# A change to a kernel

A Trainium2 kernel in raw Bass. Each change is traced through the code before it is run; then its result is given, and at the end why.

## The inputs

The reference program's inputs, by name, type and shape:

~~~text
x: float32 [3125, 256]
src: int32 [100000]
dst: int32 [100000]
L0_gnn_w_in: float32 [256, 256]
L0_gnn_b_in: float32 [256]
L0_gnn_ln1_g: float32 [2, 256]
L0_gnn_ln1_b: float32 [2, 256]
L0_gnn_ln2_g: float32 [2, 256]
L0_gnn_ln2_b: float32 [2, 256]
L0_gnn_wq: float32 [2, 256, 256]
L0_gnn_bq: float32 [2, 256]
L0_gnn_wk: float32 [2, 256, 256]
L0_gnn_bk: float32 [2, 256]
L0_gnn_wv: float32 [2, 256, 256]
L0_gnn_bv: float32 [2, 256]
L0_gnn_wo: float32 [2, 256, 256]
L0_gnn_bo: float32 [2, 256]
L0_gnn_w1: float32 [2, 256, 1024]
L0_gnn_b1: float32 [2, 1024]
L0_gnn_w2: float32 [2, 1024, 256]
L0_gnn_b2: float32 [2, 256]
L0_ffn_Wr: float32 [256, 8]
L0_ffn_br: float32 [8]
L0_ffn_W1: float32 [8, 256, 512]
L0_ffn_b1: float32 [8, 512]
L0_ffn_W2: float32 [8, 512, 256]
L0_ffn_b2: float32 [8, 256]
L0_ffn_gamma: float32 [256]
L0_ffn_beta: float32 [256]
~~~

## The kernel

This version passes the check below. Parts that the changes do not touch are left out, as marked.

~~~python
from contextlib import ExitStack
import concourse.bass as bass
from concourse import mybir
ALU = mybir.AluOpType
ACT = mybir.ActivationFunctionType
AX = mybir.AxisListType
F32 = mybir.dt.float32
BF16 = mybir.dt.bfloat16
I32 = mybir.dt.int32
U32 = mybir.dt.uint32
N, D, E = 3125, 256, 100000
H, DH = 8, 32
LAYERS, FFN = 2, 1024
NEXP, FE, TOPK = 8, 512, 2
# ... lines 15 to 17 left out
TN = 125
NT = N // TN
BT = 5
NBATCH = NT // BT
BLK = 512
NBLK = -(-E // BLK)
CH = BLK // P
VG = 4
NG = -(-(NBLK + NT - 1) // VG)
NG += -(NG - 2) % 3
NV = NG * VG
GC = VG * CH
NC = NV * CH
HV = NV // 2
LB = NBLK // 2
BIG = 1e30
ROW = 2 * D
WOFF = D - 2 * H
WCOL = D + 2 * H
QC = D + H
# ... lines 38 to 42 left out
def hold(eng, sem, value, passed):
    eng.wait_ge(sem, value)
    eng.sem_inc(passed, 1)
class Steps:
    def __init__(self, sem, base=0):
        self.sem, self.base, self.n = sem, base, 0
    def did(self, ins):
        ins.then_inc(self.sem, 1)
        self.n += 1
        return self.n
    def sync(self, eng, n=None):
        eng.wait_ge(self.sem, self.base + (self.n if n is None else n))
PASSES = {
    "in": ["norm", "turn", "proj", "norm", "turn", "qkv"],
    "mid": ["agg", "turn", "proj", "norm", "turn", "mlp", "norm", "turn", "qkv"],
    "last": ["agg", "turn", "proj", "norm", "turn", "mlp", "norm"],
    "moe": ["take", "turn", "mlp", "norm"],
}
def count(kind, *names):
    return sum(s in names for s in PASSES[kind])
PREP_IND = 16
# ... lines 64 to 70 stand in the diff
        def sb(name, shape, dt=F32):
            return ctx.enter_context(nc.sbuf_tensor(name, shape, dt))
        def sem(name):
            return ctx.enter_context(nc.semaphore(name))
        def scratch(name, shape, dt=F32):
            return nc.dram_tensor(name, shape, dt, kind="Internal").ap()
        src_rows = scratch("src_rows", [NBLK + 1, BLK], I32)
        dst_rows = scratch("dst_rows", [NBLK + 1, BLK], I32)
        key_line = scratch("key_line", [1, NC * P + 2])
        dl_line = scratch("dl_line", [1, NC * P], BF16)
        pen_f = scratch("pen_f", [1, NC * P + P], BF16)
        pen_b = scratch("pen_b", [1, NC * P], BF16)
        kv_table = scratch("kv_table", [N, ROW])
        kv_table2 = scratch("kv_table2", [N, ROW])
        h_dram = scratch("h_dram", [N, D])
        ring = sb("ring", [P, RING])
        acc = sb("acc", [TN, NT * WCOL])
        qs = sb("qs", [TN, NT * 3 * QC], BF16)
# ... lines 89 to 126 left out
        small = sb("small", [P, 64])
        stat = sb("stat", [TN, BT, 6])
        mv = sb("mv", [TN, BT, 2])
        rs = sb("rs", [TN, BT])
        exp_ix = sb("exp_ix", [1, 2], I32)
        o = 0
        def part(n, p=P):
            nonlocal o
            v = ring[0:p, o:o + n]
            o += n
            return v
        up_T = part(FFN // P * BT * TN).rearrange("p (f n) -> p f n", f=FFN // P)
        kv_b = part(BT * ROW, TN).rearrange("p (j c) -> p j c", j=BT)
        tok = part(BT * D, TN).rearrange("p (j c) -> p j c", j=BT)
        tok_T = part(2 * BT * TN).rearrange("p (a n) -> p a n", a=2)
        qf = part(BT * QC, TN).rearrange("p (j c) -> p j c", j=BT)
# ... lines 143 to 148 stand in the diff
        w_down = part(FFN // P * D).rearrange("p (f n) -> p f n", f=FFN // P)
        row_qkv, row_sq, row_down = part(3 * D, 1), part(D, 1), part(D, 1)
        assert o <= RING
        o = 0
        e_i = part(2 * 2 * BLK, HV).rearrange("p (a m e) -> p a m e", a=2, m=2)
        e_src = part(2 * BLK, HV).rearrange("p (m e) -> p m e", m=2)
        e_dst = part(2 * BLK, HV).rearrange("p (m e) -> p m e", m=2)
        e_val = part(2 * BLK, HV).rearrange("p (m e) -> p m e", m=2)
        e_key = part(2 * BLK, HV).rearrange("p (m e) -> p m e", m=2)
        e_dl = part(2 * BLK, HV).rearrange("p (m e) -> p m e", m=2)
        e_prev = part(2 * BLK, HV).rearrange("p (m e) -> p m e", m=2)
        e_next = part(2 * BLK, HV).rearrange("p (m e) -> p m e", m=2)
# ... lines 161 to 171 left out
        bank = [ctx.enter_context(nc.psum_tensor(f"bank{i}", [P, 512], F32)) for i in range(8)]
        b_q, b_ss, b_acc, b_ch, b_p, b_hot = bank[0:2], bank[2], bank[3:5], bank[5], bank[6], bank[7]
        hot_T = b_hot[:, 0:CH * P // 2].bitcast(BF16).rearrange("p (c e) -> p c e", c=CH)
        chunk = ring[:, :].rearrange("p (g c w) -> p g c w", g=SLOTS, c=GC)
        acc_t = acc[:, :].rearrange("p (t w) -> p t w", t=NT)
        iota_v = part(NV)
        ind = part(2 * NV, LB).rearrange("p (a v) -> p a v", a=2)
        assert o <= RING
        S = {n: sem(n) for n in (
            "sp_passed", "pool_passed", "dve_passed", "pool_const", "pads", "edges_in", "edges_copied", "last_in", "prep", "prep_pe", "blocks", "keys", "penalties",
            "prep_done", "edges_over", "rows_in", "lines_out", "lines_in", "turned_rows",
            "w_in_dma", "w_pe", "w_dve", "w_step", "kv_out", "h_out", "out_done", "pass_over",
            "tab0", "tab1", "tab2", "hot_turned", "hot_copied", "onehot", "q_ready", "q_used", "score", "ss_ready", "ss_copied",
            "ch_dve", "ch_pe", "ch_act", "ix_staged", "w_ready", "d_ready", "agg", "agg_used", "edge_step", "route",
# ... lines 186 to 192 stand in the diff
        PASS_NO = {"in": 0, "mid": 1, "last": 2, "moe": 3}
        b2_rows = x_in[0:1, 0:TOPK, :]
        MLP_CUT = ((0, 3 * TN), (3 * TN, 2 * TN))
        def tiles_of(engine, visit, n):
            _, t = nc.values_load_multi_w_load_instructions(
                t_row[0:1, bass.ds(visit, n)], engines=[engine], min_val=0, max_val=NT - 1,
                skip_runtime_bounds_check_because="t_row is a count cut off at NT - 1")
            return t
        def in_slots(eng, group):
            for k in range(SLOTS):
                group(k, k, True)
# ... lines 204 to 218 left out
        vec, ten, sca, gps, syn = nc.vector, nc.tensor, nc.scalar, nc.gpsimd, nc.sync
        @block.sync
        def _(sp):
            sp.dma_start(o_load.bitcast(I32), A["src"].rearrange("(p c) -> p c", p=TN)).then_inc(S["edges_in"], 16)
            sp.dma_start(o_load2.bitcast(I32), A["dst"].rearrange("(p c) -> p c", p=TN)).then_inc(S["edges_in"], 16)
# ... lines 224 to 227 left out
            sp.dma_start(li[LB - 1:LB, 1:2], A["dst"].rearrange("(a e) -> a e", a=1)[:, E - 1:E]).then_inc(S["last_in"], 16)
# ... lines 229 to 239 left out
            sp.dma_start(key_line[:, 0:1], small[0:1, 10:11]).then_inc(S["lines_out"], 16)
            sp.dma_start(key_line[:, NC * P + 1:NC * P + 2], small[0:1, 10:11]).then_inc(S["lines_out"], 16)
# ... lines 242 to 257 left out
            def load_w(kind, layer):
# ... lines 259 to 262 left out
                else:
                    todo += [(w_sq[:, :, :], A["L0_gnn_wo"][layer].rearrange("(a p) n -> p a n", p=P)),
# ... lines 265 to 268 left out
                             (row_down[:, :], A["L0_gnn_b2"][layer:layer + 1, :]),
                             (g_col[:, 2, :], A["L0_gnn_ln2_g"][layer].rearrange("(a p) -> p a", p=P)),
                             (g_col[:, 3, :], A["L0_gnn_ln2_b"][layer].rearrange("(a p) -> p a", p=P))]
                if kind in ("in", "mid"):
                    nl = 0 if kind == "in" else layer + 1
                    for i, n in enumerate("qkv"):
                        todo += [(w_qkv[:, :, i * D:(i + 1) * D], A[f"L0_gnn_w{n}"][nl].rearrange("(a p) n -> p a n", p=P)),
                                 (row_qkv[:, i * D:(i + 1) * D], A[f"L0_gnn_b{n}"][nl:nl + 1, :])]
                    todo += [(g_col[:, 0, :], A["L0_gnn_ln1_g"][nl].rearrange("(a p) -> p a", p=P)),
                             (g_col[:, 1, :], A["L0_gnn_ln1_b"][nl].rearrange("(a p) -> p a", p=P))]
                for o_, i_ in todo:
# ... lines 280 to 294 stand in the diff
                            sp.dma_start(kv_out.rearrange("(t p) c -> p t c", p=TN)[:, bass.ds(it * BT + j, 1), :],
# ... lines 296 to 308 stand in the diff
                        hold(sp, S["agg"], k * VG + (layer * NV - (SLOTS - 1) * VG), S["sp_passed"])
                    t = S[f"tab{slot}"]
                    for hh in range(H):
                        for d, line in ((0, pen_f), (1, pen_b)):
                            sp.dma_start(pens[hh * GC:(hh + 1) * GC, slot, d, :],
                                         line[:, bass.ds(k * (GC * P), GC * P)].rearrange("a (c e) -> (a c) e", e=P)).then_inc(t, 16)
                    sp.dma_start(dt[:, slot, :], dl_line[:, bass.ds(k * (GC * P), GC * P)].to_broadcast([TN, GC * P])).then_inc(t, 16)
                in_slots(sp, group)
            sp.wait_ge(S["prep_done"], 1)
            load_w("in", 0)
            kv_in = kv_out = kv_table
# ... lines 320 to 324 left out
            kv_out = kv_table2
            dense("mid")
            kv_in = kv_table2
# ... lines 328 to 334 left out
            sp.dma_start(w_qkv[:, 0, 0:2 * NEXP].rearrange("p (a n) -> p a n", a=2), A["L0_ffn_Wr"].rearrange("(a p) n -> p a n", p=P)).then_inc(r, 16)
            sp.dma_start(row_qkv[:, 0:NEXP], A["L0_ffn_br"].rearrange("(a n) -> a n", a=1)).then_inc(r, 16)
            sp.dma_start(row_qkv[:, D:2 * D], A["L0_ffn_gamma"].rearrange("(a n) -> a n", a=1)).then_inc(r, 16)
            sp.dma_start(row_qkv[:, 2 * D:3 * D], A["L0_ffn_beta"].rearrange("(a n) -> a n", a=1)).then_inc(r, 16)
            sp.wait_ge(S["chosen"], 1)
            f = FE // P
            for i in range(TOPK):
                ex = sp.value_load(exp_ix[0:1, i:i + 1], min_val=0, max_val=NEXP - 1)
                sp.dma_start(w_up[:, :, i * FE:(i + 1) * FE], A["L0_ffn_W1"].rearrange("x (a p) n -> p (x a) n", p=P)[:, bass.ds(ex * 2, 2), :]).then_inc(r, 16)
                sp.dma_start(up_bias[:, i * f:(i + 1) * f], A["L0_ffn_b1"].rearrange("x (f p) -> p (x f)", p=P)[:, bass.ds(ex * f, f)]).then_inc(r, 16)
                sp.dma_start(w_down[:, i * f:(i + 1) * f, :], A["L0_ffn_W2"].rearrange("x (f p) n -> p (x f) n", p=P)[:, bass.ds(ex * f, f), :]).then_inc(r, 16)
                sp.dma_start(b2_rows[:, i, :], A["L0_ffn_b2"][bass.ds(ex, 1), :]).then_inc(r, 16)
            dense("moe")
        @block.gpsimd
        def _(pool):
            c = S["pool_const"]
            gps.iota(iota_f[:, :], pattern=[[1, P]], base=0, channel_multiplier=0, allow_small_or_imprecise_dtypes=True).then_inc(c, 1)
            gps.iota(iota_p[:, :], pattern=[[0, 1]], base=0, channel_multiplier=1, allow_small_or_imprecise_dtypes=True).then_inc(c, 1)
            gps.iota(iota_v, pattern=[[1, NV]], base=0, channel_multiplier=0, allow_small_or_imprecise_dtypes=True).then_inc(c, 1)
# ... lines 354 to 359 left out
            for a, rows in enumerate((src_rows, dst_rows)):
                for m in range(2):
                    gps.indirect_dma_start(out=e_i[:, a, m, :].bitcast(I32), out_offset=None, in_=rows,
                                           in_offset=bass.IndirectOffsetOnAxis(ap=small[0:HV, 12 + m:13 + m].bitcast(U32), axis=0)).then_inc(S["rows_in"], 16)
            def dense(kind):
                s, n_norm = PS[kind], count(kind, "norm")
                with pool.Fori(0, NBATCH) as it:
                    for k in range(n_norm):
                        hold(pool, s["stat"], it * (n_norm * BT) + (k + 1) * BT, S["pool_passed"])
                        gps.tensor_scalar(rs[:, :], mv[:, :, 1], EPS, 1.0, ALU.add, ALU.mult).then_inc(s["rs_step"], 1)
                        hold(pool, s["rs_step"], it * n_norm + k + 1, S["pool_passed"])
                        gps.tensor_tensor(rs[:, :], rs[:, :], half[0:TN, :], ALU.pow).then_inc(s["rs_ready"], 1)
            def gathers(layer):
                def group(k, slot, first):
                    if not first:
                        hold(pool, S["agg"], k * VG + (layer * NV - (SLOTS - 1) * VG - VG + 1), S["pool_passed"])
                    gps.tensor_copy(stage_ix[:, slot, :], src_ix[:, bass.ds(k * GC, GC)]).then_inc(S["ix_staged"], 1)
                    hold(pool, S["ix_staged"], k + (layer * NG + 1), S["pool_passed"])
                    for cc in range(GC):
                        if cc and cc % CH == 0 and not first:
                            hold(pool, S["agg"], k * VG + (layer * NV - SLOTS * VG + cc // CH + 1), S["pool_passed"])
                        gps.indirect_dma_start(out=chunk[:, slot, cc, :], out_offset=None, in_=table,
                                               in_offset=bass.IndirectOffsetOnAxis(ap=stage_ix[:, slot, cc:cc + 1], axis=0)).then_inc(gath[slot][cc // CH], 16)
                in_slots(pool, group)
            dense("in")
            pool.wait_ge(S["kv_out"], NT * 16)
            pool.wait_ge(S["pass_over"], 1)
            pool.wait_ge(S["h_out"], NBATCH * 16)
# ... lines 388 to 390 left out
            pool.wait_ge(S["kv_out"], 2 * NT * 16)
            pool.wait_ge(S["pass_over"], 2)
            pool.wait_ge(S["h_out"], 2 * NBATCH * 16)
# ... lines 394 to 398 left out
        def _(pe):
# ... lines 400 to 402 left out
            for m in range(2):
                for j in range(2):
                    mm = ten.matmul(bank[1][0:HV, m:m + 1], ind[:, j, m * HV:(m + 1) * HV], ones[0:LB, 0:1], start=(j == 0), stop=(j == 1))
            mm.then_inc(S["prep_pe"], 1)
            pe.wait_ge(S["pool_const"], 5)
            pe.wait_ge(S["penalties"], 1)
            for a, t in enumerate((e_src, e_next)):
                for m in range(2):
                    for j in range(CH):
                        mm = ten.transpose(bank[2 + 2 * a + m][:, j * HV:(j + 1) * HV], t[:, m, j * P:(j + 1) * P], ident[0:HV, 0:HV])
            mm.then_inc(S["turned_rows"], 1)
            ten.transpose(bank[0][0:H, 256:256 + P], lane_h[:, :], ident[:, :]).then_inc(S["turned_rows"], 1)
            def fold(kind):
                pe.wait_ge(S["w_in_dma"], 16 * W_TOTAL[kind])
                mm = None
                if kind in ("in", "mid"):
                    for c0, c1, b in ((0, 512, bank[4]), (512, 768, bank[5])):
                        for a in range(2):
                            mm = ten.matmul(b[0:1, 0:c1 - c0], g_col[:, 1, a:a + 1], w_qkv[:, a, c0:c1], start=(a == 0), stop=(a == 1))
                if kind in ("mid", "last"):
                    for f in range(FFN // P):
                        for a in range(2):
                            mm = ten.matmul(bank[6][:, f:f + 1], w_up[:, a, f * P:(f + 1) * P], g_col[:, 3, a:a + 1], start=(a == 0), stop=(a == 1))
                mm.then_inc(S["w_pe"], 1)
            def dense(kind):
                s = PS[kind]
# ... lines 429 to 434 stand in the diff
                        if stage == "turn":
                            for j in range(BT):
                                pe.wait_ge(s["tok"], it * n_turn + turn + j + 1)
                                if j >= 2:
                                    pe.wait_ge(s["evac"], it * n_turn + turn + j - 1)
                                for a in range(2):
                                    mm = ten.transpose(bank[j % 2][:, a * TN:(a + 1) * TN], tok[:, j, a * P:(a + 1) * P], ident[0:TN, 0:TN])
                                mm.then_inc(s["turned"], 1)
                            turn += BT
# ... lines 444 to 451 stand in the diff
                                    mm = ten.matmul(o_, tok_T[:, a, j * TN:(j + 1) * TN], w_sq[:, a, :], start=False, stop=(a == 1))
                                mm.then_inc(s["mm"], 1)
                            used += BT
                        elif stage == "mlp":
                            pe.wait_ge(s["evac"], it * n_turn + turn)
                            for n in range(n_mlp):
                                f, (c0, cn) = n // 2, MLP_CUT[n % 2]
                                if n >= 4:
                                    pe.wait_ge(s["gelu"], it * n_mlp + n - 3)
                                for a in range(2):
                                    mm = ten.matmul(bank[n % 4][:, 0:cn], w_up[:, a, f * P:(f + 1) * P], tok_T[:, a, c0:c0 + cn], start=(a == 0), stop=(a == 1))
# ... lines 463 to 470 stand in the diff
                                    mm = ten.matmul(o_, up_T[:, f, j * TN:(j + 1) * TN], w_down[:, f, :], start=False, stop=(f == FFN // P - 1))
                                mm.then_inc(s["mm"], 1)
                            used += BT
                        elif stage == "qkv":
                            for j in range(BT):
                                pe.wait_ge(s["evac"], it * n_turn + turn - BT + j + 1)
                                if j >= 2:
                                    pe.wait_ge(s["kvc"], it * BT + j - 1)
                                for c0, c1, b in ((0, 512, bank[4 + 2 * (j % 2)]), (512, 768, bank[5 + 2 * (j % 2)])):
                                    ten.matmul(b[0:TN, 0:c1 - c0], ones[0:1, 0:TN], row_qkv[:, c0:c1], start=True, stop=False)
                                    for a in range(2):
                                        mm = ten.matmul(b[0:TN, 0:c1 - c0], tok_T[:, a, j * TN:(j + 1) * TN], w_qkv[:, a, c0:c1], start=False, stop=(a == 1))
                                mm.then_inc(s["mm"], 1)
            def edges(layer):
                def queries(k, slot, t, pairs, first=False):
# ... lines 486 to 490 left out
                    for b in pairs:
                        if not (first and b < 2):
                            pe.wait_ge(S["q_used"], gk * (GC // 2) + b - 1)
                        for cc in (2 * b, 2 * b + 1):
                            hot = dt[:, slot, cc * P:(cc + 1) * P]
                            for p3 in range(3):
                                mm = ten.matmul(b_q[b % 2][:, cc % 2 * D:(cc % 2 + 1) * D], hot, qs[:, bass.ds(t[b // 2] * (3 * QC) + p3 * QC, D)], start=(p3 == 0), stop=(p3 == 2))
                            for p3 in range(3):
                                mm = ten.matmul(b_ss[:, cc * H:(cc + 1) * H], hot, qs[:, bass.ds(t[b // 2] * (3 * QC) + (p3 * QC + D), H)], start=(p3 == 0), stop=(p3 == 2))
                        mm.then_inc(S["q_ready"], 1)
                def turn_hot(k, slot, v, first):
                    if not (first and v == 0):
                        pe.wait_ge(S["hot_copied"], k * VG + (layer * NV + v))
                    for c4 in range(CH):
                        cc = v * CH + c4
                        mm = ten.transpose(hot_T[:, c4, 0:TN], dt[:, slot, cc * P:(cc + 1) * P], ident_b[0:TN, 0:TN])
                    mm.then_inc(S["hot_turned"], 1)
                def maxima(k, n):
                    pe.wait_ge(S["ch_dve"], (k + layer * NG) * CH_DVE + {1: C_SP, 2: C_ENDS, 3: C_XY}[n])
                    if n == 1:
                        mm = ten.transpose(b_ch[:, 0:P], sp_e[:, :, :].rearrange("p h c -> p (h c)"), ident[:, :])
                    elif n == 2:
                        mm = ten.matmul(b_ch[0:H, 128:160], lane_h[:, :], ends[:, :, :].rearrange("p a c -> p (a c)"), start=True, stop=True)
                    else:
                        mm = ten.matmul(b_ch[:, 160:192], lane_hT[:, :], flows, start=True, stop=True)
                    mm.then_inc(S["ch_pe"], 1)
                def step(k, slot, turn, first, left):
# ... lines 518 to 525 left out
                    def sums(v):
# ... lines 527 to 530 left out
                        for c4 in range(CH):
                            cc = v * CH + c4
                            mm = ten.matmul(b_acc[v % 2][0:TN, 0:WCOL], dhot[:, cc, :], chunk[:, slot, cc, WOFF:ROW], start=(c4 == 0), stop=(c4 == CH - 1))
# ... lines 534 to 582 left out
            for a in range(2):
                for t in range(NT):
                    mm = ten.matmul(bank[0][:, a:a + 1], acc_t[:, t, a * P:(a + 1) * P], ones[0:TN, 0:1], start=(t == 0), stop=(t == NT - 1))
            mm.then_inc(S["route_pe"], 1)
            pe.wait_ge(S["route_dma"], 64)
            pe.wait_ge(S["route"], R_MEAN)
            for a in range(2):
                mm = ten.matmul(bank[1][0:1, 0:NEXP], small[:, a:a + 1], w_qkv[:, 0, a * NEXP:(a + 1) * NEXP], start=(a == 0), stop=(a == 1))
            mm.then_inc(S["route_pe"], 1)
            ten.matmul(bank[7][0:TN, :], ones[0:1, 0:TN], row_qkv[:, D:3 * D], start=True, stop=True).then_inc(S["route_pe"], 1)
            pe.wait_ge(S["route"], R_TOPW)
            ten.matmul(bank[2][:, 0:TOPK], ones[0:1, :], small[0:1, 62:64], start=True, stop=True).then_inc(S["route_pe"], 1)
# ... lines 595 to 597 left out
        def _(act):
            def dense(kind):
                s = PS[kind]
                n_turn, n_mm = count(kind, "turn") * BT, count(kind, "proj", "mlp", "qkv") * BT
                n_mlp = FFN // P * 2
                with act.Fori(0, NBATCH) as it:
                    turn = mm = 0
                    for stage in PASSES[kind]:
                        if stage == "turn":
                            for j in range(BT):
                                act.wait_ge(s["turned"], it * n_turn + turn + j + 1)
                                sca.activation(tok_T[:, :, j * TN:(j + 1) * TN], bank[j % 2][:, 0:2 * TN].rearrange("p (a n) -> p a n", a=2), ACT.Copy).then_inc(s["evac"], 1)
                            turn += BT
                        elif stage == "mlp":
                            for n in range(n_mlp):
                                f, (c0, cn) = n // 2, MLP_CUT[n % 2]
# ... lines 614 to 619 stand in the diff
                                sca.activation(qf[:, j, 0:D], b0[0:TN, 0:D], ACT.Copy)
# ... lines 621 to 630 stand in the diff
                def copy_self(k, slot):
                    act.wait_ge(S["q_ready"], (k + layer * NG) * (GC // 2) + GC // 2)
                    sca.activation(ss_e[:, slot, :, :].rearrange("p h c -> p c h"), b_ss[:, 0:P].rearrange("p (c h) -> p c h", h=H), ACT.Copy).then_inc(S["ss_copied"], 1)
                def step(k, slot, turn, first, left):
                    gk = k + layer * NG
                    def copy_hot(v):
                        act.wait_ge(S["hot_turned"], gk * VG + v + 1)
                        sca.activation(dhot[:, v * CH:(v + 1) * CH, :], hot_T[:, :, 0:TN], ACT.Copy).then_inc(S["hot_copied"], 1)
                    c = S["ch_act"]
                    act.wait_ge(S["ch_dve"], gk * CH_DVE + C_DM)
                    sca.activation(m_new[:, 2:3], m_new[:, 1:2], ACT.Exp).then_inc(c, 1)
                    copy_hot(0)
# ... lines 643 to 647 left out
                    sca.activation(b_p[:, 0:P].rearrange("p (c h) -> p c h", h=H), a0, ACT.Exp).then_inc(c, 1)
                    sca.activation(chunk[:, slot, :, WOFF:WOFF + H], a0, ACT.Exp).then_inc(c, 1)
                    sca.activation(own_e[:, :], arg[:, 1, :], ACT.Exp).then_inc(c, 1)
# ... lines 651 to 661 left out
            for n, (at, i_, w, b_) in enumerate(((R_E1, 8, NEXP, 58), (R_E2, 16, NEXP, 58), (R_E3, 60, TOPK, 58))):
                act.wait_ge(S["route"], at)
                sca.activation(small[0:1, i_:i_ + w], small[0:1, i_:i_ + w], ACT.Exp, bias=small[0:1, b_:b_ + 1]).then_inc(S["route_act"], 1)
            dense("moe")
        @block.vector
        def _(v):
# ... lines 668 to 670 left out
            vec.memset(small[0:1, 10:11], -2.0).then_inc(S["pads"], 1)
# ... lines 672 to 740 left out
            v.sem_inc(S["prep_done"], 1)
            def fold(kind):
# ... lines 743 to 753 left out
                    ws.sync(v)
                    ws.did(ts(row_qkv[:, 0:D], row_qkv[:, 0:D], sc, None, ALU.mult))
                if kind in ("mid", "last"):
                    ws.did(tt(up_bias[:, :], up_bias[:, :], bank[6][:, 0:FFN // P], ALU.add))
                    for a in range(2):
                        ws.did(ts(w_up[:, a, :], w_up[:, a, :], g_col[:, 2, a:a + 1], None, ALU.mult))
                ws.sync(v)
                assert ws.n == W_STEPS[kind], ws.n
                v.sem_inc(S["w_dve"], 1)
            def dense(kind):
                s = PS[kind]
# ... lines 765 to 856 stand in the diff
                es.did(vec.memset(acc[:, :], 0.0))
                es.did(vec.memset(g_run[:, GC:GC + 1], -BIG))
                es.sync(v)
                def onehot(k, slot, turn):
                    v.wait_ge(S[f"tab{slot}"], turn * (17 * 16) + (layer * USES[slot] + 1) * 17 * 16)
                    ts(dt[:, slot, :], dt[:, slot, :], iota_p[0:TN, :], None, ALU.is_equal).then_inc(S["onehot"], 1)
                def scores(k, slot, turn, b):
                    gk = k + layer * NG
                    if b % 2 == 0:
                        v.wait_ge(gath[slot][b // 2], turn * (CH * 16) + (layer * USES[slot] + 1) * CH * 16)
                    v.wait_ge(S["q_ready"], gk * (GC // 2) + b + 1)
                    pair = chunk[:, slot, 2 * b:2 * b + 2, 0:D]
                    tt(pair, pair, b_q[b % 2][:, :].rearrange("p (c w) -> p c w", c=2), ALU.mult).then_inc(S["q_used"], 1)
                    if b % 2:
                        v.wait_ge(S["q_used"], gk * (GC // 2) + b + 1)
                        c0 = 2 * b - 2
                        vec.tensor_reduce(s_e[:, slot, :, c0:c0 + CH].rearrange("p h c -> p c h"),
                                          chunk[:, slot, c0:c0 + CH, 0:D].rearrange("p c (h d) -> p c h d", h=H), AX.X, ALU.add).then_inc(S["score"], 1)
# ... lines 875 to 891 left out
                def over_chunks(k, st):
                    st.sync(v)
                    pe(k, 2)
                    c0 = k * GC
# ... lines 896 to 903 left out
                def step(k, slot, turn, first, left):
# ... lines 905 to 908 left out
                    head = Steps(S["ch_dve"], (gk + 1) * CH_DVE)
# ... lines 910 to 916 left out
                    def weigh(q):
                        val = chunk[:, slot, q * CH:(q + 1) * CH, D:ROW].rearrange("p c (d h) -> p c d h", h=H)
# ... lines 919 to 985 left out
                head = Steps(S["ch_dve"], layer * NG * CH_DVE)
# ... lines 987 to 1067 left out
~~~

## The check

Each version is built for the chip and then run in the instruction-level simulator with its race detector on. The run must end, and the outputs must be finite and agree with the reference within bounds. A version can fail by a data race, a semaphore race, a deadlock, NaN or inf, wrong values, a read of memory that it has not written, or a refusal by the build. The simulator fills memory that was never written with NaN and refuses most reads of bytes that still belong to an earlier tile.

## Change 1, to the kernel above

~~~diff
--- before.py
+++ after.py
@@ -64,7 +64,8 @@
 C_SP, C_ENDS, C_XY, C_DM, C_MU, C_ARG, C_SELF = 1, 5, 8, 10, 18, 21, 23
 R_MEAN, R_E1, R_E2, R_E3, R_TOPW, R_WEIGHTS = 1, 4, 17, 38, 41, 46
 W_STEPS = {"in": 7, "mid": 10, "last": 3}
-D_STEPS = {"in": 21, "mid": 26, "last": 21, "moe": 25}
+H_STEPS = {"in": 5, "mid": 5, "last": 5, "moe": 0}
+D_STEPS = {"in": 19, "mid": 24, "last": 16, "moe": 21}
 def program(nc, A, out):
     ctx = ExitStack()
     with ctx, nc.allow_non_contiguous_dma(reason="index tables and columns of vectors, once"):
@@ -143,6 +144,9 @@
         qr = part(BT * QC, TN).rearrange("p (j c) -> p j c", j=BT)
         x_in = part(BT * D, TN).rearrange("p (j c) -> p j c", j=BT)
         h_b = part(BT * D, TN).rearrange("p (j c) -> p j c", j=BT)
+        own_v = part(BT * D, TN).rearrange("p (j c) -> p j c", j=BT)
+        h_spare = kv_b.rearrange("p j c -> p (j c)")[:, 0:BT * D].rearrange("p (j c) -> p j c", j=BT)
+        h_n = {"mid": x_in, "last": h_spare, "moe": h_spare}
         w_qkv = part(2 * 3 * D).rearrange("p (a n) -> p a n", a=2)
         w_sq = part(2 * D).rearrange("p (a n) -> p a n", a=2)
         w_up = part(2 * FFN).rearrange("p (a n) -> p a n", a=2)
@@ -186,7 +190,7 @@
             "route_dma", "route_pe", "route_act", "chosen")}
         gath = [[sem(f"gath{g}{q}") for q in range(VG)] for g in range(SLOTS)]
         PS = {k: {n: sem(f"{n}_{k}") for n in (
-            "x_in", "stat", "rs_ready", "rs_step", "dve", "tok", "turned", "evac", "mm", "used", "up", "gelu", "qf", "kvc", "cast", "rest", "done")}
+            "x_in", "x_late", "out_free", "head", "stat", "rs_ready", "rs_step", "dve", "tok", "turned", "evac", "mm", "bank_free", "up", "gelu", "kvc", "done")}
             for k in PASSES}
         CH_DVE, CH_PE, CH_ACT = 23, 5, 4
         W_TOTAL = {"in": 10, "mid": 26, "last": 34}
@@ -280,15 +284,28 @@
                     sp.dma_start(o_, i_).then_inc(S["w_in_dma"], 16)
             def dense(kind):
                 s, no = PS[kind], PASS_NO[kind]
-                with sp.Fori(0, NBATCH) as it:
-                    def rows(t, c0=0, c1=None):
-                        return t.rearrange("(t p) c -> p t c", p=TN)[:, bass.ds(it * BT, BT), c0:c1]
-                    if kind in ("in", "last"):
-                        sp.dma_start(x_in[:, :, :], rows(A["x"])).then_inc(s["x_in"], 16)
-                    if kind != "in":
-                        sp.dma_start(h_b[:, :, :], rows(h_dram)).then_inc(s["x_in"], 16)
-                    if kind in ("mid", "last"):
-                        sp.dma_start(kv_b[:, :, D:ROW], rows(kv_in, D, ROW)).then_inc(s["x_in"], 16)
+                n_tok, n_used = count(kind, "turn") * BT, count(kind, "proj", "mlp") * BT
+                def rows(t, it, c0=0, c1=None):
+                    return t.rearrange("(t p) c -> p t c", p=TN)[:, bass.ds(it * BT, BT), c0:c1]
+                def load_x(it):
+                    sp.dma_start(x_in[:, :, :], rows(A["x"], it)).then_inc(s["x_late" if kind == "last" else "x_in"], 16)
+                def load_h(it):
+                    sp.dma_start(h_n[kind][:, :, :], rows(h_dram, it)).then_inc(s["x_in"], 16)
+                def load_v(it):
+                    sp.dma_start(own_v[:, :, :], rows(kv_in, it, D, ROW)).then_inc(s["x_in"], 16)
+                def batch(it, last):
+                    if not last:
+                        if kind == "in":
+                            hold(sp, s["tok"], it * n_tok + BT, S["sp_passed"])
+                            load_x(it + 1)
+                        if kind in ("mid", "last"):
+                            hold(sp, s["tok"], it * n_tok + BT, S["sp_passed"])
+                            load_v(it + 1)
+                            hold(sp, s["bank_free"], it * n_used + BT + 3, S["sp_passed"])
+                            load_h(it + 1)
+                        if kind == "last":
+                            hold(sp, s["stat"], it * (2 * BT) + 2 * BT, S["sp_passed"])
+                            load_x(it + 1)
                     if kind in ("in", "mid"):
                         for j in range(BT):
                             hold(sp, s["kvc"], it * BT + j + 1, S["sp_passed"])
@@ -296,13 +313,25 @@
                                          kv_b[:, j:j + 1, :]).then_inc(S["kv_out"], 16)
                     hold(sp, s["done"], it + 1, S["sp_passed"])
                     if kind == "moe":
-                        sp.dma_start(rows(out), h_b[:, :, :]).then_inc(S["out_done"], 16)
-                        hold(sp, S["out_done"], it * 16 + 16, S["sp_passed"])
+                        sp.dma_start(rows(out, it), h_b[:, :, :]).then_inc(S["out_done"], 16)
+                        if not last:
+                            load_h(it + 1)
+                        hold(sp, S["out_done"], it * 16 + 16, s["out_free"])
                     else:
-                        sp.dma_start(rows(h_dram), h_b[:, :, :]).then_inc(S["h_out"], 16)
-                        hold(sp, S["h_out"], it * 16 + (no * NBATCH + 1) * 16, S["sp_passed"])
-                    if kind in ("in", "mid"):
-                        hold(sp, S["kv_out"], it * (BT * 16) + (no * NBATCH + 1) * BT * 16, S["sp_passed"])
+                        sp.dma_start(rows(h_dram, it), h_b[:, :, :]).then_inc(S["h_out"], 16)
+                        if kind in ("in", "mid"):
+                            hold(sp, S["kv_out"], it * (BT * 16) + (no * NBATCH + 1) * BT * 16, S["sp_passed"])
+                        hold(sp, S["h_out"], it * 16 + (no * NBATCH + 1) * 16, s["out_free"])
+                sp.sem_inc(s["out_free"], 1)
+                if kind in ("mid", "last"):
+                    load_v(0)
+                if kind != "in":
+                    load_h(0)
+                if kind in ("in", "last"):
+                    load_x(0)
+                with sp.Fori(0, NBATCH - 1) as it:
+                    batch(it, False)
+                batch(NBATCH - 1, True)
             def tables(layer):
                 def group(k, slot, first):
                     if not first:
@@ -429,6 +458,7 @@
                 n_turn, n_mm = count(kind, "turn") * BT, count(kind, "proj", "mlp", "qkv") * BT
                 n_used = count(kind, "proj", "mlp") * BT
                 n_mlp = FFN // P * 2
+                FREE = [2, 3, 3, 4, 5]
                 with pe.Fori(0, NBATCH) as it:
                     turn = used = kvc = 0
                     for stage in PASSES[kind]:
@@ -444,8 +474,7 @@
                         elif stage == "proj":
                             for j in range(BT):
                                 pe.wait_ge(s["evac"], it * n_turn + turn - BT + j + 1)
-                                if j >= 3:
-                                    pe.wait_ge(s["used"], it * n_used + used + j - 2)
+                                pe.wait_ge(s["bank_free"], it * n_used + used + FREE[j])
                                 o_ = bank[4 + j % 3][0:TN, 0:D]
                                 ten.matmul(o_, ones[0:1, 0:TN], row_sq[:, :], start=True, stop=False)
                                 for a in range(2):
@@ -463,8 +492,7 @@
                                 mm.then_inc(s["up"], 1)
                             pe.wait_ge(s["gelu"], it * n_mlp + n_mlp)
                             for j in range(BT):
-                                if j >= 3:
-                                    pe.wait_ge(s["used"], it * n_used + used + j - 2)
+                                pe.wait_ge(s["bank_free"], it * n_used + used + FREE[j])
                                 o_ = bank[4 + j % 3][0:TN, 0:D]
                                 ten.matmul(o_, ones[0:1, 0:TN], row_down[:, :], start=True, stop=False)
                                 for f in range(FFN // P):
@@ -614,6 +642,7 @@
                                 act.wait_ge(s["up"], it * n_mlp + n + 1)
                                 sca.activation(up_T[:, f, c0:c0 + cn], bank[n % 4][:, 0:cn], ACT.Gelu, bias=up_bias[:, f:f + 1]).then_inc(s["gelu"], 1)
                         elif stage == "qkv":
+                            act.wait_ge(s["out_free"], it + 1)
                             for j in range(BT):
                                 act.wait_ge(s["mm"], it * n_mm + mm + j + 1)
                                 b0, b1 = bank[4 + 2 * (j % 2)], bank[5 + 2 * (j % 2)]
@@ -621,10 +650,6 @@
                                 sca.activation(kv_b[:, j, 0:D], b0[0:TN, D:2 * D], ACT.Copy)
                                 sca.activation(kv_b[:, j, D:ROW].rearrange("p (d h) -> p h d", h=H),
                                                b1[0:TN, 0:D].rearrange("p (h d) -> p h d", h=H), ACT.Copy).then_inc(s["kvc"], 1)
-                            for r, src in ((0, qf), (1, qr)):
-                                act.wait_ge(s["qf"], it * 2 + r + 1)
-                                dst = qs[:, bass.ds(it * (BT * 3 * QC) , BT * 3 * QC)].rearrange("p (j r c) -> p j r c", j=BT, r=3)[:, :, r, :]
-                                sca.activation(dst, src, ACT.Copy).then_inc(s["cast"], 1)
                         if stage in ("proj", "mlp"):
                             mm += BT
             def edges(layer):
@@ -765,92 +790,118 @@
                 n_tok, n_mm = count(kind, "turn") * BT, count(kind, "proj", "mlp", "qkv") * BT
                 n_used = count(kind, "proj", "mlp") * BT
                 n_norm = count(kind, "norm")
-                n_x = {"in": 16, "mid": 32, "last": 48, "moe": 16}[kind]
-                with v.Fori(0, NBATCH) as it:
+                n_x = {"in": 16, "mid": 32, "last": 32, "moe": 16}[kind]
+                def tiles_of_batch(it):
+                    return acc[:, bass.ds(it * (BT * WCOL), BT * WCOL)].rearrange("p (j w) -> p j w", j=BT)
+                def norm(it, no, src, dst, ready, st):
+                    for j in range(BT):
+                        st.did(vec.bn_stats(stat[:, j, :], src[:, j, :]))
+                    hold(v, st.sem, st.base + st.n, S["dve_passed"])
+                    for j in range(BT):
+                        vec.bn_aggr(mv[:, j, :], stat[:, j, :]).then_inc(s["stat"], 1)
+                    v.wait_ge(s["stat"], it * (n_norm * BT) + (no + 1) * BT)
+                    v.wait_ge(s["rs_ready"], it * n_norm + no + 1)
+                    for j in range(BT):
+                        ins = ts(dst[:, j, 0:D], src[:, j, :], mv[:, j, 0:1], rs[:, j:j + 1], ALU.subtract, ALU.mult)
+                        if ready is None:
+                            st.did(ins)
+                        else:
+                            ins.then_inc(ready, 1)
+                def head(it):
+                    st = Steps(s["head"], it * H_STEPS[kind])
+                    if kind != "moe":
+                        v.wait_ge(s["x_in"], it * n_x + n_x)
+                    tiles = tiles_of_batch(it)
+                    if kind == "in":
+                        norm(it, 0, x_in, tok, s["tok"], st)
+                    elif kind == "moe":
+                        for j in range(BT):
+                            vec.tensor_copy(tok[:, j, :], tiles[:, j, 0:D]).then_inc(s["tok"], 1)
+                    else:
+                        z, own = tiles[:, :, 0:H], tiles[:, :, H:2 * H]
+                        val = tiles[:, :, 2 * H:WCOL].rearrange("p j (d h) -> p j d h", h=H)
+                        den = small[0:TN, 0:BT * H].rearrange("p (j h) -> p j h", h=H)
+                        mine = own_v.rearrange("p j (d h) -> p j d h", h=H)
+                        st.did(tt(den, z, own, ALU.add)); st.sync(v)
+                        st.did(ts(den, den, 1e-30, None, ALU.max)); st.sync(v)
+                        st.did(vec.reciprocal(den, den))
+                        st.did(tt(mine, mine, own.rearrange("p j (a h) -> p j a h", a=1).to_broadcast([TN, BT, DH, H]), ALU.mult)); st.sync(v)
+                        st.did(tt(mine, mine, val, ALU.add)); st.sync(v)
+                        for j in range(BT):
+                            tt(tok[:, j, :].rearrange("p (h d) -> p d h", h=H), own_v[:, j, :].rearrange("p (d h) -> p d h", h=H),
+                               den[:, j:j + 1, :].to_broadcast([TN, DH, H]), ALU.mult).then_inc(s["tok"], 1)
+                    assert st.n == H_STEPS[kind], (kind, st.n)
+                def batch(it, last):
                     st = Steps(s["dve"], it * D_STEPS[kind])
-                    mm = used = norm = tokn = 0
-                    v.wait_ge(s["x_in"], it * n_x + n_x)
-                    tiles = acc[:, bass.ds(it * (BT * WCOL), BT * WCOL)].rearrange("p (j w) -> p j w", j=BT)
-                    for k, stage in enumerate(PASSES[kind]):
-                        if stage == "agg":
-                            z, own = tiles[:, :, 0:H], tiles[:, :, H:2 * H]
-                            val = tiles[:, :, 2 * H:WCOL].rearrange("p j (d h) -> p j d h", h=H)
-                            den = small[0:TN, 0:BT * H].rearrange("p (j h) -> p j h", h=H)
-                            st.did(tt(den, z, own, ALU.add)); st.sync(v)
-                            st.did(ts(den, den, 1e-30, None, ALU.max)); st.sync(v)
-                            st.did(vec.reciprocal(den, den)); st.sync(v)
-                            mine = kv_b[:, :, D:ROW].rearrange("p j (d h) -> p j d h", h=H)
-                            def over_d(x):
-                                return x.rearrange("p j (a h) -> p j a h", a=1).to_broadcast([TN, BT, DH, H])
-                            st.did(tt(mine, mine, over_d(own), ALU.mult)); st.sync(v)
-                            st.did(tt(mine, mine, val, ALU.add)); st.sync(v)
-                            for j in range(BT):
-                                tt(tok[:, j, :].rearrange("p (h d) -> p d h", h=H), kv_b[:, j, D:ROW].rearrange("p (d h) -> p d h", h=H),
-                                   den[:, j:j + 1, :].to_broadcast([TN, DH, H]), ALU.mult).then_inc(s["tok"], 1)
-                            tokn += BT
-                        elif stage == "take":
-                            for j in range(BT):
-                                vec.tensor_copy(tok[:, j, :], tiles[:, j, 0:D]).then_inc(s["tok"], 1)
-                            tokn += BT
-                        elif stage in ("proj", "mlp"):
+                    mm = used = 0
+                    norms, turns = int(kind == "in"), 1
+                    tiles = tiles_of_batch(it)
+                    stages = PASSES[kind][1:]
+                    def next_head():
+                        if not last:
+                            v.wait_ge(s["evac"], it * n_tok + n_tok)
+                            head(it + 1)
+                    v.wait_ge(s["out_free"], it + 1)
+                    if kind == "moe":
+                        next_head()
+                    for k, stage in enumerate(stages):
+                        if stage in ("proj", "mlp"):
                             for j in range(BT):
                                 v.wait_ge(s["mm"], it * n_mm + mm + j + 1)
                                 r = bank[4 + j % 3][0:TN, 0:D]
                                 if kind == "in":
-                                    vec.tensor_copy(h_b[:, j, :], r).then_inc(s["used"], 1)
+                                    ins = vec.tensor_copy(h_b[:, j, :], r)
                                 elif kind == "moe":
-                                    tt(tok[:, j, :], tok[:, j, :], r, ALU.add).then_inc(s["used"], 1)
+                                    ins = tt(tiles[:, j, 0:D], tiles[:, j, 0:D], r, ALU.add)
+                                elif stage == "proj":
+                                    ins = tt(h_b[:, j, :], h_n[kind][:, j, :], r, ALU.add)
                                 else:
-                                    tt(h_b[:, j, :], h_b[:, j, :], r, ALU.add).then_inc(s["used"], 1)
+                                    ins = tt(h_b[:, j, :], h_b[:, j, :], r, ALU.add)
+                                ins.then_inc(s["bank_free"], 1)
                             mm += BT
                             used += BT
-                            v.wait_ge(s["used"], it * n_used + used)
+                            hold(v, s["bank_free"], it * n_used + used + 3, S["dve_passed"])
                             if kind == "last" and stage == "mlp":
+                                v.wait_ge(s["x_late"], it * 16 + 16)
                                 st.did(tt(h_b[:, :, :], h_b[:, :, :], x_in[:, :, :], ALU.add)); st.sync(v)
                         elif stage == "norm":
-                            src = x_in[:, :, :] if kind == "in" and norm == 0 else tok if kind == "moe" else h_b[:, :, :]
-                            for j in range(BT):
-                                st.did(vec.bn_stats(stat[:, j, :], src[:, j, :]))
-                            hold(v, s["dve"], st.base + st.n, S["dve_passed"])
-                            for j in range(BT):
-                                vec.bn_aggr(mv[:, j, :], stat[:, j, :]).then_inc(s["stat"], 1)
-                            norm += 1
-                            v.wait_ge(s["stat"], it * (n_norm * BT) + norm * BT)
-                            v.wait_ge(s["rs_ready"], it * n_norm + norm)
-                            feeds = k + 1 < len(PASSES[kind])
-                            for j in range(BT):
-                                dst = tok[:, j, :] if kind != "last" or feeds else tiles[:, j, 0:D]
-                                ins = ts(dst, src[:, j, :], mv[:, j, 0:1], rs[:, j:j + 1], ALU.subtract, ALU.mult)
-                                if feeds:
-                                    ins.then_inc(s["tok"], 1)
-                                else:
-                                    st.did(ins)
+                            feeds = k + 1 < len(stages)
+                            src = tiles[:, :, 0:D] if kind == "moe" else h_b
+                            dst = tok if feeds else h_b if kind == "moe" else tiles
+                            norm(it, norms, src, dst, s["tok"] if feeds else None, st)
+                            norms += 1
                             if feeds:
-                                tokn += BT
+                                turns += 1
+                                if turns == n_tok // BT:
+                                    next_head()
                             else:
-                                st.sync(v)
-                            if kind == "moe":
-                                for j in range(BT):
-                                    st.did(tt(tok[:, j, :], tok[:, j, :], bank[7][0:TN, 0:D], ALU.mult)); st.sync(v)
-                                    st.did(tt(tok[:, j, :], tok[:, j, :], bank[7][0:TN, D:2 * D], ALU.add)); st.sync(v)
-                                    st.did(tt(h_b[:, j, :], h_b[:, j, :], tok[:, j, :], ALU.add))
                                 st.sync(v)
                         elif stage == "qkv":
                             for j in range(BT):
                                 v.wait_ge(s["kvc"], it * BT + j + 1)
                                 st.did(tt(qr[:, j, 0:D], qf[:, j, 0:D], kv_b[:, j, 0:D], ALU.mult)); st.sync(v)
-                                ins = vec.tensor_reduce(qf[:, j, D:QC], qr[:, j, 0:D].rearrange("p (h d) -> p h d", h=H), AX.X, ALU.add)
-                                st.did(ins)
+                                st.did(vec.tensor_reduce(qf[:, j, D:QC], qr[:, j, 0:D].rearrange("p (h d) -> p h d", h=H), AX.X, ALU.add))
                             st.sync(v)
-                            v.sem_inc(s["qf"], 1)
                             q3 = qs[:, bass.ds(it * (BT * 3 * QC), BT * 3 * QC)].rearrange("p (j r c) -> p j r c", j=BT, r=3)
-                            v.wait_ge(s["cast"], it * 2 + 1)
-                            tt(qr, qf, q3[:, :, 0, :], ALU.subtract).then_inc(s["qf"], 1)
-                            v.wait_ge(s["cast"], it * 2 + 2)
-                            st.did(tt(q3[:, :, 2, :], qr, q3[:, :, 1, :], ALU.subtract))
+                            st.did(vec.tensor_copy(q3[:, :, 0, :], qf)); st.sync(v)
+                            st.did(tt(qr, qf, q3[:, :, 0, :], ALU.subtract)); st.sync(v)
+                            st.did(vec.tensor_copy(q3[:, :, 1, :], qr)); st.sync(v)
+                            st.did(tt(q3[:, :, 2, :], qr, q3[:, :, 1, :], ALU.subtract)); st.sync(v)
+                    if kind == "moe":
+                        v.wait_ge(s["x_in"], it * n_x + n_x)
+                        gain, shift = bank[7][0:TN, 0:D], bank[7][0:TN, D:2 * D]
+                        for x, op in ((gain, ALU.mult), (shift, ALU.add)):
+                            for j in range(BT):
+                                st.did(tt(h_b[:, j, :], h_b[:, j, :], x, op))
                             st.sync(v)
+                        st.did(tt(h_b[:, :, :], h_b[:, :, :], h_n[kind][:, :, :], ALU.add)); st.sync(v)
                     assert st.n == D_STEPS[kind], (kind, st.n)
                     v.sem_inc(s["done"], 1)
+                v.sem_inc(s["bank_free"], 3)
+                head(0)
+                with v.Fori(0, NBATCH - 1) as it:
+                    batch(it, False)
+                batch(NBATCH - 1, True)
                 v.sem_inc(S["pass_over"], 1)
             def edges(layer):
                 es = Steps(S["edge_step"], layer * 2)
~~~

### Trace

1. Hunks in order.
- Constants: `H_STEPS` is new and `D_STEPS` changes.
- Ring layout: `own_v` is added, `h_spare` aliases `kv_b`, and `h_n` picks the buffer for h.
- Semaphores: `used, qf, cast, rest` leave; `x_late, out_free, head, bank_free` come.
- sync: loads for batch it+1 move into batch it. There is a prologue, a loop of NBATCH-1 trips and a peeled last batch.
- tensor: `FREE[j]` waits on `bank_free` guard banks 4 to 6.
- scalar: an `out_free` wait before qkv; the casts to `qs` are gone.
- vector: `head(it)` is split off and runs ahead through `next_head`; the casts move here; moe works in `tiles` and `h_b`.

2. Space. The parts of the ring are 5000 + 2560 + 1280 + 1250 + 1320 + 1320 + 1280 + 1280, then `own_v` 1280, then 1536 + 512 + 2048 + 2048 + 1280 = 23994 words. `chunk` divides the ring into SLOTS x 16 x 512 words. SLOTS is left out, but the step `NG += -(NG - 2) % 3` points to 3, so 24576 words. The margin is 582 words (2328 bytes), and `assert o <= RING` holds. Semaphores per pass: 17 names before, 17 after.

3. Step counts. Head: agg has sum, max, reciprocal, multiply, add = 5; "in" has 5 bn_stats; moe has 0. Batch "in": 5 for the norm, 10 + 4 for qkv = 19. "mid": 5 + 5 + 14 = 24. "last": 5 + 1 + 5 + 5 = 16. moe: 5 + 5 + 10 + 1 = 21. All equal the tables, so the asserts and the bases of `Steps` agree.

4. `bank_free`. It starts at 3 through `v.sem_inc(s["bank_free"], 3)`. Bank 4 is used by j = 0 and 3, bank 5 by 1 and 4, bank 6 by 2. In a stage with `used` reads before it, j=0 needs the prior stage's j=3 read: 3 + used - 5 + 4 = used + 2. j=1 needs used + 3; j=2 needs used + 1 and waits for used + 3; j=3 needs used + 4; j=4 needs used + 5. `FREE = [2, 3, 3, 4, 5]` covers each. First trip: waits 2, 3, 3 pass on the initial 3, and 4 and 5 need the first two reads. The vector side waits for `used + 3` before its norm, so `h_b` is complete there.

5. Do qkv matmuls of batch it and proj of it+1 collide in banks 4 to 7, now that the head runs early? The qkv PE waits `kvc` only from j=2 on, so the ACT reads of j = 3 and 4 may be pending. Proj of it+1 waits `s["evac"]` at it*n_turn + turn - BT + j + 1. That evac is an ACT instruction behind all of batch it's qkv copies, and the Trainium skill's PSUM page gives ScalarE a strict FIFO queue. The reads come first.

6. `tok`. In "mid", n_tok is 15: head 5, two norms 10. `turns` starts at 1 and reaches 3 after the second norm; `next_head` then waits evac 15 for it=0, 30 for it=1. All transposes have read `tok` by then, and head(1) lifts tok to 20, which PE awaits in trip 1. "in" and "last" reach 2 = 10/5. moe calls `next_head` at the batch's start, with evac 5, before the mlp: PE needs only `tok_T`. PE turns batch it+1 only after its own mlp, so `tok_T` is not overwritten early. Banks 0 and 1 are free because `pe.wait_ge(s["gelu"], ...)` or the qkv evac waits precede.

7. Loads in "mid". Prologue: `load_v(0)` and `load_h(0)` give x_in 32. Batch 0: sync holds tok 5, which head(0)'s five final products give after reading `own_v`; `load_v(1)`. Then bank_free 8, that is 3 + 5, after proj read `x_in`; `load_h(1)`. head(1) waits 64, later in v's order than proj, so nothing waits in a circle. `load_v(2)` comes after tok 20, after head(1) consumed 64, so no increments mix. Batch 4 is peeled and loads nothing.

8. "last". `h_spare` lies in `kv_b`, which has no qkv use in this pass. head(1) runs before mlp of batch 0 and needs 64 on x_in only; `load_x(1)` waits stat 10 on `x_late`. The add of `x_in` is synced before the second norm that lifts stat to 10. Batch 1 waits x_late 32. No early load of x stands in the way of `next_head`.

9. "in". `load_x(1)` follows tok 5, after all normalisations of `x_in`. head(1) raises stat from 10 to 15; the pool's trip 1, k=0 awaits 15, and v waits rs_ready 3. `mv` and `rs` are not rewritten while another engine reads: each norm waits for `rs_ready`, and the next bn_aggr stands behind the readers on one FIFO.

10. Output buffers. `out_free` is 1 at the start, then one more per batch after the h store has landed; for "in" and "mid" the `kv_out` hold comes earlier. v waits it + 1 before writing `h_b`; ACT waits it + 1 before writing `kv_b` and `qf`. Is `qf` still being read by v in batch it-1? The increment comes after `done`, which v raises after `st.sync`. So the removed cast handshakes leave no gap. Before its hold on `done`, sync has issued the loads that head(it+1) waits for, and head(it+1) waits for no `out_free`: no deadlock.

11. Casts on v: `tensor_copy(q3[..0..], qf)` then sync, subtract then sync, copy then sync, subtract then sync. Each read after write on the engine has a wait, which the Trainium skill's VectorE page demands. Values match the old three-part split.

12. moe. `tiles` holds what `tok` held, so adding r there is the same sum; the wait on bank_free precedes the norm. gain and shift loops each end in `st.sync(v)`; one operand is in PSUM, allowed for VectorE. h is added from `h_spare` after `x_in` reaches 16(it + 1), and `load_h(it + 1)` waits for `done`. `b2_rows` lives in `x_in`, and moe does not load there. The final DMA reads `h_b` until `out_free`.

13. Pass boundaries. Loads of batch 0 write ring bytes that gathers used; the guard before `load_w` in lines 320 to 334 is left out, and the old first loads and the weights stood behind the same place. DRAM rows of batch it+1 read beside a store of batch it are disjoint, and "mid" reads kv_table while it writes kv_table2.

14. Weighing. No fault was met. The riskiest new access is proj of the next batch into banks 4 to 6 while ACT drains qkv, closed by the evac wait in step 5; next is the reuse of `qf` and `kv_b`, closed by `act.wait_ge(s["out_free"], it + 1)`. What remains is the unseen guard at the start of each pass. The forecast is a pass.

Verdict before the run: it passes the check (chance of passing: 86 in 100).

### Result

The version passed the check.

## Why change 1 passed

A near version failed with a data race:

~~~text
PsumBankConflict: PSUM bank conflict (core 0): PE WRITE(bank4) and the earlier DVE READ(bank4) both use PSUM bank 4, partitions 0-31, and nothing orders them: the earlier instruction is DVE instruction #5624 and engine PE is only synchronized with DVE instructions through #5622.
Prior Instruction I-12689 : DVE TensorTensor wait:S[mm_last]>=R[DVE_tmp_12686] out=[dt.float32@ring_set+14778:[[24576, 125], [1, 256]]] in=[dt.float32@ring_set+14778:[[24576, 125], [1, 256]], dt.float32@bank4_set:[[512, 125], [1, 256]]] op=AluOpType.add  update:S[used_last]++1
[cut]
~~~

From that version to this one (the hunks that bear on the fault; 3 others are left out):

~~~diff
--- before.py
+++ after.py
@@ -459,4 +459,5 @@
                 n_used = count(kind, "proj", "mlp") * BT
                 n_mlp = FFN // P * 2
+                FREE = [2, 3, 3, 4, 5]
                 with pe.Fori(0, NBATCH) as it:
                     turn = used = kvc = 0
@@ -474,6 +475,5 @@
                             for j in range(BT):
                                 pe.wait_ge(s["evac"], it * n_turn + turn - BT + j + 1)
-                                if j >= 3:
-                                    pe.wait_ge(s["used"], it * n_used + used + j - 2)
+                                pe.wait_ge(s["bank_free"], it * n_used + used + FREE[j])
                                 o_ = bank[4 + j % 3][0:TN, 0:D]
                                 ten.matmul(o_, ones[0:1, 0:TN], row_sq[:, :], start=True, stop=False)
@@ -859,8 +858,8 @@
                                 else:
                                     ins = tt(h_b[:, j, :], h_b[:, j, :], r, ALU.add)
-                                ins.then_inc(s["used"], 1)
+                                ins.then_inc(s["bank_free"], 1)
                             mm += BT
                             used += BT
-                            v.wait_ge(s["used"], it * n_used + used)
+                            hold(v, s["bank_free"], it * n_used + used + 3, S["dve_passed"])
                             if kind == "last" and stage == "mlp":
                                 v.wait_ge(s["x_late"], it * 16 + 16)
@@ -899,4 +898,5 @@
                     assert st.n == D_STEPS[kind], (kind, st.n)
                     v.sem_inc(s["done"], 1)
+                v.sem_inc(s["bank_free"], 3)
                 head(0)
                 with v.Fori(0, NBATCH - 1) as it:
~~~

The easiest place to break is bank 4 between batches in "last". `next_head()` now fills `tok` for batch it+1 before the mlp sums of batch it are read. PE's turn and evac waits for that next batch therefore no longer imply that DVE has finished with banks 4 and 5. In the kernel before the change, DVE filled the next `tok` only after waiting for all of `used`, and that ordered the pair.

The near version shows the gap. Its DVE read adds into ring offset 14778, which is `h_b` (14010) plus 3 x 256, so it is the mlp read of j=3 in bank 4. The last wait in that mlp loop (j=4) covers reads up to j=1, and the message agrees: PE is synchronized through #5622, two before #5624. The PE write is likely the next batch's proj at j=0, since `if j >= 3` gives j=0 no wait; the message does not print it.

`pe.wait_ge(s["bank_free"], it * n_used + used + FREE[j])` closes this. With the initial 3, the prior j=3 read makes the count used + 2, which is `FREE[0]`; the prior j=4 read makes used + 3, which is `FREE[1]`. The deciding rule is in the message: one bank, the same partitions, two engines, nothing ordering them. The Trainium skill's PSUM page also calls this a hardware error.

The trace in hindsight. The forecast was right. Step 4 decided it: its counts used + 2, + 3, + 1, + 4 and + 5 recompute correctly against `FREE`. It did not say that the early head makes the wait for j=0 necessary, and step 14 ranked the ScalarE drain of qkv as riskiest instead. The sums in step 2 (23994 words, 582 spare), the counts in step 3 and the semaphore values in steps 6 to 9 also hold. Step 2 guessed SLOTS; the message's row stride of 24576 confirms the ring width. Step 13 rested on left-out lines for the guard at the start of a pass; the passing run settles that doubt for the simulator, while a chip run is not run.

To carry over. When work for the next batch is moved ahead of the last reads of this one, list each PSUM bank's final reader in the old batch and check that the first write of the new batch waits for that read, including the first trips of the inner loop that had no wait of their own.
